# A change to a kernel

A Trainium2 kernel in raw Bass. Each change is traced through the code before it is run; then its result is given, and at the end why.

## The kernel

This version passes the check below. Parts that the changes do not touch are left out, as marked.

~~~python
import concourse.bass as bass
from concourse import mybir
from contextlib import ExitStack
def binary_conv_then_gated_ssm_block(
    nc: bass.Bass,
    x_d: bass.AP,
    conv_k_d: bass.AP,
    w1_d: bass.AP,
    w2_d: bass.AP,
    lsa_d: bass.AP,
    A_d: bass.AP,
    d_w_d: bass.AP,
# ... lines 13 to 20 left out
):
# ... lines 22 to 27 left out
    P = 128
    NB, H, W, C = x_d.shape
    HW = H * W
    NJ = C // P
    GS = C // 32
    RS = 16
    NS = H // RS
    SP = RS * W
    NT = SP // P
    TG = NT // 2
    TP = TG * P
    RT = TP // W
    HB = RT // 2 * W
# ... lines 41 to 46 left out
    KS, PAD = 7, 3
    NST = A_d.shape[1]
    NRED = w1_d.shape[2]
# ... lines 50 to 63 stand in the diff
        def sb(name, shape, dt=fp32):
            return ctx.enter_context(nc.sbuf_tensor(name, shape, dt))
        def pb(name, shape, dt=fp32):
            return ctx.enter_context(nc.psum_tensor(name, shape, dt))
        def sem(name):
            return ctx.enter_context(nc.semaphore(name))
        xt = sb("xt", [P, NJ, HW])
        stage = sb("stage", [P, 4 * SP])
        xin = [stage[:, b * SP:(b + 1) * SP].rearrange("p (t c) -> p t c", c=C) for b in range(3)]
        xm = [stage[:, 3 * SP + b * TP:3 * SP + (b + 1) * TP] for b in range(2)]
# ... lines 74 to 79 stand in the diff
        hsum = sb("hsum", [P, SP])
        squares = hsum[:, 0:SP // 2].bitcast(bf16)
        SQ = TP // 4
        srow = [hsum[:, SP // 2 + b * 2 * SQ:SP // 2 + (b + 1) * 2 * SQ].rearrange("p (a n) -> p a n", a=2)
                for b in range(2)]
        scratch = sb("scratch", [P, 4 * TP], fp16)
# ... lines 86 to 90 left out
        ident = sb("ident", [P, P])
# ... lines 92 to 109 left out
        par = sb("par", [P, NB, 2 * NJ])
# ... lines 111 to 115 left out
        psum = pb("psum", [P, 8 * 512])
        bank = [psum[:, b * 1024:(b + 1) * 1024] for b in range(4)]
# ... lines 118 to 125 left out
        out_strips = out_d.rearrange("b h w c -> b (h w) c")
        def strip(t, j, s):
            return t[:, j, s * SP:(s + 1) * SP]
        NU = H2 // RT
# ... lines 130 to 138 left out
        def banks(t, n):
            return t.rearrange("p (b n) -> p b n", n=512)[:, :, 0:n]
        class Steps:
            def __init__(self, eng, done, base):
                self.eng, self.done, self.base, self.n = eng, done, base, 0
            def __call__(self, ins):
                ins.then_inc(self.done, 1)
                self.n += 1
                self.eng.wait_ge(self.done, self.base + self.n)
        holds = sem("holds")
        def hold(eng, done, value):
            eng.wait_ge(done, value)
            eng.sem_inc(holds, 1)
        scol = sb("scol", [P, 6])
        dcol = sb("dcol", [P, 2])
        states = sb("states", [P, GI])
        lsa = sb("lsa", [H, KS * KS * 2])
# ... lines 156 to 161 stand in the diff
        x_in = [sem(f"x_in{b}") for b in range(3)]
        turned = sem("turned")
# ... lines 164 to 174 left out
        stored = [[sem(f"stored{u}_{j}") for j in range(NJ)] for u in range(NU)]
# ... lines 176 to 199 left out
        SIGN_STEPS = 2 * NJ + NJ * NU
# ... lines 201 to 212 left out
        def turns(b, ring, n):
            return (n + ring - 1 - b) // ring
        with nc.Block() as block:
            @block.sync
            def _(sp):
# ... lines 218 to 239 left out
                def max_out(i):
                    sp.wait_ge(rows_made, i + 1)
                    sp.dma_start(feat_d[1, i, :].rearrange("(b p) -> b p", p=P), pmax_rows[:, :]
                                 ).then_inc(feats_out, 16)
                for dst, src in ((kraw, conv_k_d), (w1, w1_d), (w2, w2_d), (gammas, gamma_d), (betas, beta_d)):
# ... lines 245 to 250 stand in the diff
                    for i in range(GI):
                        sp.dma_start(scol[i * NST:(i + 1) * NST, col:col + 1],
                                     src.rearrange("(n o) -> n o", o=1)).then_inc(p2_params, 16)
# ... lines 254 to 260 stand in the diff
                        sp.wait_ge(turned, i * NTILE + NTILE)
                        for p in range(3):
# ... lines 263 to 265 left out
                        sums_out(i - 2, NS - 1)
                    if channels:
# ... lines 268 to 273 stand in the diff
                        for c in range(4):
                            load_g(i - 1, c)
# ... lines 276 to 304 left out
                for b in range(2):
                    sp.wait_ge(sum_out[b], NB * 16 * turns(b, 2, NS) + 1)
            @block.gpsimd
            def _(pool):
                steps = Steps(pool, consts_made, 0)
                steps(nc.gpsimd.memset(ident[:, :], 0.0))
                steps(nc.gpsimd.affine_select(out=ident[:, :], in_=ident[:, :], compare_op=ALU.not_equal, fill=1.0,
                                              base=0, pattern=[[-1, P]], channel_multiplier=1))
                steps(nc.gpsimd.memset(groups[:, :], 1.0))
                view = groups[:, :].rearrange("p (g c) -> p g c", c=GS)
                steps(nc.gpsimd.affine_select(out=view, in_=view, compare_op=ALU.is_ge, fill=0.0,
                                              base=0, pattern=[[-GS, P // GS], [0, GS]], channel_multiplier=1))
                steps(nc.gpsimd.affine_select(out=view, in_=view, compare_op=ALU.is_ge, fill=0.0,
                                              base=GS - 1, pattern=[[GS, P // GS], [0, GS]], channel_multiplier=-1))
# ... lines 319 to 324 stand in the diff
                for b in range(2):
                    act.sem_inc(sum_out[b], 1)
                def evacuate(i, n, reuse):
# ... lines 328 to 333 left out
                    src = turned_ps(n)[:, 0:TP].rearrange("c (t p) -> c p t", t=TG)
# ... lines 335 to 351 left out
                def inverse_deviation(i):
                    act.wait_ge(var_made, i + 1)
                    nc.scalar.activation(st[:, 6, :], st[:, 5, :], ACT.Ln).then_inc(ln_made, 1)
                    act.wait_ge(ln_made, i + 1)
                    nc.scalar.activation(st[:, 7, :], st[:, 6, :], ACT.Exp, scale=-0.5).then_inc(rstd_made, 1)
# ... lines 357 to 451 left out
            def _(dve):
# ... lines 453 to 456 left out
                steps(nc.vector.tensor_scalar(kval[:, :, :], kval[:, :, :], -2.0, None, ALU.add))
                steps(nc.vector.tensor_reduce(border[:, :], kval[:, :, :], AX, ALU.add))
                steps(nc.vector.tensor_scalar(border[:, :], border[:, :], -HALF, None, ALU.mult))
# ... lines 460 to 465 stand in the diff
                def mean_of_x(i):
                    steps = Steps(dve, mean_steps, i * 2)
# ... lines 468 to 474 left out
                def make_signs(i, u, j):
                    base = i * SIGN_STEPS + (2 * NJ + NJ * u + j if u else 3 * j)
                    if u == 0:
                        row = signs[:, j, 0:1, 1:1 + W]
                        compare(row, (H2 - 1, H2), j, ALU.mult, PACK).then_inc(sign_steps, 1)
                        dve.wait_ge(sign_steps, base + 1)
# ... lines 481 to 483 left out
                        base = base + 2
                    r0 = u * RT
                    rows = signs[:, j, 1 + r0:1 + r0 + RT, 1:1 + W]
                    compare(rows, (H2 + r0, H2 + r0 + RT), j, ALU.mult, PACK).then_inc(sign_steps, 1)
                    dve.wait_ge(sign_steps, base + 1)
                    nc.vector.scalar_tensor_tensor(
                        rows, xt[:, j, r0 * W:(r0 + RT) * W].rearrange("p (h w) -> p h w", w=W),
                        mean0[:, j:j + 1], rows, ALU.is_ge, ALU.add).then_inc(signs_made, 1)
                def add_convolution(i, u, j):
                    k = 2 * u + j
                    b = k % 2
                    base = i * (3 * NU * NJ) + 3 * k
# ... lines 496 to 498 left out
                    dve.wait_ge(unpack_steps, base + 1)
                    nc.vector.tensor_tensor(packed[b], packed[b], low_p[b], ALU.subtract).then_inc(unpack_steps, 1)
# ... lines 501 to 509 left out
                def image_sums(i):
# ... lines 511 to 523 left out
                    dve.sem_inc(sums_made, 1)
                    assert steps.n == ST1
                def image_variance(i):
# ... lines 527 to 534 left out
                    dve.sem_inc(var_made, 1)
                    assert steps.n == ST2
                def attention_inputs(i):
# ... lines 538 to 547 left out
                    dve.sem_inc(fc_in_made, 1)
                    assert steps.n == ST3
                def gate_argument(i):
# ... lines 551 to 553 left out
                    dve.sem_inc(gexp_in, 1)
                    assert steps.n == ST5
                def image_gate(i):
                    steps = Steps(dve, st_steps, i * ST_STEPS + ST1 + ST2 + ST3 + ST5)
                    dve.wait_ge(gexp_made, i + 1)
                    steps(nc.vector.tensor_scalar(st[:, 13, :], st[:, 12, :], 1.0, None, ALU.add))
# ... lines 560 to 566 stand in the diff
                    assert steps.n == ST6
                def max_halves(i, c):
# ... lines 569 to 634 left out
            def _(pe):
# ... lines 636 to 769 left out
                for c in range(NP):
                    pe.wait_ge(averaged, (NB - 1) * NP + (c if c >= 9 else c - 1))
# ... lines 772 to 982 stand in the diff
                    k = min(IB, NB - b * IB)
                    out = s_bank[b // 2][0:H, (b % 2) * 512:(b % 2) * 512 + k * W]
                    for dw in range(KS):
                        for f in range(2):
# ... lines 987 to 1017 stand in the diff
                                        gate_rows[:, s * SP + b * BW:s * SP + (b + 1) * BW], start=True, stop=True)
            return last
# ... lines 1020 to 1026 left out
        arrived3 = [sem(f"arrived3_{s}") for s in range(NS)]
# ... lines 1028 to 1036 left out
        gate_ps3 = [banks(psum[:, b * 2048:(b + 1) * 2048], BW) for b in range(2)]
        U3, Q3 = 3, 4
        with nc.Block() as block:
# ... lines 1040 to 1051 stand in the diff
                step(NIT - 1, False)
            @block.tensor
            def _(pe):
                with pe.Fori(0, NIT) as it:
                    for n in range(NN):
                        pe.wait_ge(arrived3[n % NS], it * 64 + 32 * (n // NS + 1))
                        pe.wait_ge(u_made3, it * (2 * NN) + 2 * (n - 1) + U3)
                        broadcast_gate(gate_ps3[n % 2], n % NS).then_inc(spread3, 1)
            @block.scalar
            def _(act):
                act.sem_inc(squared3, Q3)
                with act.Fori(0, NIT) as it:
                    for n in range(NN):
                        for j in range(NJ):
                            act.wait_ge(u_made3, it * (2 * NN) + 2 * n + j + 1 + U3)
                            u = xc[n % 2][:, j, :]
                            nc.scalar.activation(u, u, ACT.Square,
                                                 accum_out=g2_p[:, j, n % NS:n % NS + 1]).then_inc(squared3, 1)
                act.wait_ge(bn_var, 1)
                nc.scalar.activation(bn[:, 4, :], bn[:, 3, :], ACT.Ln).then_inc(bn_ln, 1)
                act.wait_ge(bn_ln, 1)
                nc.scalar.activation(bn[:, 5, :], bn[:, 4, :], ACT.Exp, scale=-0.5).then_inc(bn_exp, 1)
            @block.vector
            def _(dve):
                dve.sem_inc(u_made3, U3)
# ... lines 1077 to 1111 left out
                dve.sem_inc(bn_var, 1)
# ... lines 1113 to 1117 left out
                scale, shift = bn[:, 6, :], bn[:, 7, :]
# ... lines 1119 to 1125 left out
        arrived4 = [sem(f"arrived4_{s}") for s in range(NS)]
# ... lines 1127 to 1133 left out
        written = [sem(f"written{b}") for b in range(2)]
        gate_ps4 = banks(psum[:, 0:2048], BW)
        out_ps = [psum[:, (4 + b) * 512:(5 + b) * 512] for b in range(4)]
# ... lines 1137 to 1142 stand in the diff
                for s in range(NS):
                    sp.sem_inc(arrived4[s], 32)
                def step(it, more):
# ... lines 1146 to 1155 stand in the diff
                        step(it, True)
                step(NIT - 1, False)
                for b in range(2):
                    sp.wait_ge(written[b], 16 * NS * NIT + W4)
            @block.tensor
            def _(pe):
                def spread(it, n, first=False):
                    pe.wait_ge(arrived4[n % NS], it * 64 + 32 * (n // NS + 1))
                    if not first:
                        pe.wait_ge(u_made4, it * (2 * NN) + 2 * n)
                    broadcast_gate(gate_ps4, n % NS).then_inc(spread4, 1)
                spread(0, 0, True)
                spread(0, 1)
                def step(it, more):
                    for n in range(NN):
                        if n + 2 < NN or more:
                            spread(it, n + 2)
                        pe.wait_ge(x2_made, it * (2 * NN) + 2 * (n + 1) + X4)
                        for k in range(TG):
                            if k != 3:
                                pe.wait_ge(staged, it * (NN * TG) + n * TG + (k if k > 3 else k + 1))
                            for v in range(2):
                                for j in range(NJ):
                                    block_in = slots[n % NS][:, j, :].rearrange("c (p t) -> c t p", t=NT)[:, 2 * k + v, :]
                                    last = nc.tensor.transpose(
                                        out_ps[k % 4][:, v * C + j * P:v * C + (j + 1) * P], block_in, ident[:, :])
                            last.then_inc(turned4, 1)
                step(0, True)
                if NIT > 2:
                    with pe.Fori(1, NIT - 1) as it:
                        step(it, True)
                step(NIT - 1, False)
            @block.scalar
            def _(act):
                act.sem_inc(staged, E4)
                for b in range(2):
                    act.sem_inc(written[b], W4)
                def relu(it, n):
                    h = n // NS % 2
                    for j in range(NJ):
                        act.wait_ge(u_made4, it * (2 * NN) + 2 * n + j + 1)
                        u = xc[n % 2][:, j, :]
                        nc.scalar.activation(u, u, ACT.Relu, bias=bn[:, 7, j:j + 1],
                                             scale=curs[:, h, NJ + j:NJ + j + 1]).then_inc(relu_made, 1)
# ... lines 1200 to 1245 left out
def kernel(**inputs):
# ... lines 1247 to 1250 left out
    C = a["x"].shape[3]
# ... lines 1252 to 1272 left out
        args.append(nc.dram_tensor(name, v.shape, mybir.dt.from_np(v.dtype), kind="ExternalInput").ap())
# ... lines 1274 to 1276 left out
~~~

## The check

Each version is built for the chip and then run in the instruction-level simulator with its race detector on. The run must end, and the outputs must be finite and agree with the reference within bounds. A version can fail by a data race, a semaphore race, a deadlock, NaN or inf, wrong values, a read of memory that it has not written, or a refusal by the build. The simulator fills memory that was never written with NaN and refuses most reads of bytes that still belong to an earlier tile.

## Change 1, to the kernel above

~~~diff
--- before.py
+++ after.py
@@ -50,14 +50,15 @@
     GI = min(P // NST, NB)
     NGRP = NB // GI
     NPQ = HW // P
-    TC = SP
+    TC = 1024
     NQB = -(-NT // 4)
     EPS = 1e-5
     assert HB * 2 == TP and NT % 2 == 0 and NB % GI == 0
     x1_d = nc.dram_tensor("x1_scratch", (NB, NJ, P, HW), fp32, kind="Internal").ap()
     feat_d = nc.dram_tensor("feat_scratch", (2, NB, HW), fp32, kind="Internal").ap()
-    ssm_d = nc.dram_tensor("ssm_scratch", (2, NB, HW), fp32, kind="Internal").ap()
-    y_d = nc.dram_tensor("y_scratch", (NB, HW), fp32, kind="Internal").ap()
+    ssm_d = nc.dram_tensor("ssm_scratch", (NGRP, 3, GI, HW), fp32, kind="Internal").ap()
+    y_d = nc.dram_tensor("y_scratch", (NGRP, 2 * GI, HW), fp32, kind="Internal").ap()
+    bands_d = nc.dram_tensor("bands_scratch", (H, KS * 2 * H), fp32, kind="Internal").ap()
     gate_d = nc.dram_tensor("gate_scratch", (3, NB, HW), bf16, kind="Internal").ap()
     ctx = ExitStack()
     with ctx:
@@ -74,6 +75,8 @@
         xc = [sb(f"xc{b}", [P, NJ, SP]) for b in range(2)]
         xg = [xc[b // 2][:, :, :].rearrange("p j n -> p (j n)")[:, b % 2 * SP:(b % 2 + 1) * SP].rearrange(
             "p (j n) -> p j n", j=NJ) for b in range(4)]
+        bands0 = xc[0][0:H, :, :].rearrange("p j n -> p (j n)")[:, 0:KS * 2 * H].rearrange(
+            "p (d k h) -> p d k h", d=KS, k=2)
         signs_raw = sb("signs", [P, NJ * HP * WP], bf16)
         signs = signs_raw[:, :].rearrange("p (j h w) -> p j h w", j=NJ, h=HP)
         border = sb("border", [P, NJ])
@@ -156,6 +159,9 @@
         shifts = sb("shifts", [H, H + KS - 1])
         params_in = sem("params_in")
         lsa_in = sem("lsa_in")
+        bands_out = sem("bands_out")
+        band_steps = sem("band_steps")
+        p2_consts = sem("p2_consts")
         p2_params = sem("p2_params")
         consts_made = sem("consts_made")
         taps_made = sem("taps_made")
@@ -245,6 +251,7 @@
                     sp.dma_start(dst[:], src).then_inc(params_in, 16)
                 for p in range(3):
                     load_x(0, p)
+                sp.dma_start(lsa[:, :], lsa_d.broadcast_to([H, KS * KS * 2])).then_inc(lsa_in, 16)
                 for p in range(3, NP):
                     load_next_x(0, p)
                 for src, col in ((A_d[0, :], 0), (B_w_d[:, 0], 1), (B_b_d, 2), (C_w_d[:, 0], 3), (C_b_d, 4)):
@@ -254,7 +261,8 @@
                 for src, col in ((d_w_d[0, :], 0), (d_b_d, 1)):
                     sp.dma_start(dcol[:, col:col + 1],
                                  src.rearrange("(n o) -> n o", o=1).broadcast_to([P, 1])).then_inc(p2_params, 16)
-                sp.dma_start(lsa[:, :], lsa_d.broadcast_to([H, KS * KS * 2])).then_inc(lsa_in, 16)
+                sp.wait_ge(band_steps, KS * 2 * KS)
+                sp.dma_start(bands_d, bands0.rearrange("p d k h -> p (d k h)")).then_inc(bands_out, 16)
                 def image(i):
                     more, channels = i + 1 < NB, i >= 1
                     if more:
@@ -268,6 +276,8 @@
                         for u in range(NU):
                             for j in range(NJ):
                                 sp.wait_ge(stored[u][j], i * 16)
+                        if i == 1:
+                            sp.wait_ge(bands_out, 16)
                         if i >= 2:
                             sp.wait_ge(maxed, (i - 1) * NP)
                             sp.wait_ge(summed, (i - 1) * NP)
@@ -319,6 +329,15 @@
                 steps(nc.gpsimd.memset(ones3[:, :], 1.0))
                 steps(nc.gpsimd.memset(signs_raw[:, :], HALF))
                 steps(nc.gpsimd.memset(over_c[:, :], 1.0 / C))
+                steps = Steps(pool, p2_consts, 0)
+                steps(nc.gpsimd.memset(shifts[:, :], 0.0))
+                steps(nc.gpsimd.affine_select(out=shifts[:, :], in_=shifts[:, :], compare_op=ALU.not_equal, fill=1.0,
+                                              base=PAD, pattern=[[-1, H + KS - 1]], channel_multiplier=1))
+                steps(nc.gpsimd.memset(states[:, :], 1.0))
+                steps(nc.gpsimd.affine_select(out=states[:, :], in_=states[:, :], compare_op=ALU.is_ge, fill=0.0,
+                                              base=0, pattern=[[-NST, GI]], channel_multiplier=1))
+                steps(nc.gpsimd.affine_select(out=states[:, :], in_=states[:, :], compare_op=ALU.is_ge, fill=0.0,
+                                              base=NST - 1, pattern=[[NST, GI]], channel_multiplier=-1))
             @block.scalar
             def _(act):
                 nc.scalar.preload_act_table_set("natural_log_exp_and_others")
@@ -460,6 +479,21 @@
                 for j in range(NJ):
                     for t in range(9):
                         steps(nc.vector.tensor_scalar(taps[:, j, t, :], ident[:, :], kval[:, j, t:t + 1], None, ALU.mult))
+                dve.wait_ge(lsa_in, 16)
+                dve.wait_ge(p2_consts, 2)
+                for dh in range(KS):
+                    for m in range(2 * KS):
+                        dw, k = divmod(m, 2)
+                        n, at = dh * 2 * KS + m, (dh * KS + dw) * 2 + k
+                        if dh == 0:
+                            ins = nc.vector.tensor_scalar(bands0[:, dw, k, :], shifts[:, 0:H], lsa[:, at:at + 1],
+                                                          None, ALU.mult)
+                        else:
+                            dve.wait_ge(band_steps, n - 2 * KS + 1)
+                            ins = nc.vector.scalar_tensor_tensor(
+                                bands0[:, dw, k, :], shifts[:, dh:dh + H], lsa[:, at:at + 1], bands0[:, dw, k, :],
+                                ALU.mult, ALU.add)
+                        ins.then_inc(band_steps, 1)
                 def sums_of_x(i):
                     dve.wait_ge(evacuated, i * NTILE + NTILE)
                     nc.vector.tensor_reduce(xsum[:, :], xsum_p[:, :, :], AX, ALU.add).then_inc(xsum_made, 1)
@@ -560,7 +594,7 @@
                     steps(nc.vector.reciprocal(st[:, 14, :], st[:, 13, :]))
                     steps(nc.vector.tensor_tensor(cur[:, 1, :], rs, st[:, 14, :], ALU.mult))
                     steps(nc.vector.tensor_scalar(cur[:, 0, :], m1, -1.0, None, ALU.mult))
-                    steps(nc.vector.tensor_copy(par[:, bass.ds(i, 1), :],
+                    steps(nc.vector.tensor_copy(par[:, bass.ds((i + 1) % NB, 1), :],
                                                 cur[:, :, :].rearrange("p (o a) j -> p o (a j)", o=1)))
                     steps(nc.vector.tensor_tensor(gbias[:, :], cur[:, 0, :], cur[:, 1, :], ALU.mult))
                     dve.sem_inc(gate_in, 1)
@@ -772,211 +806,241 @@
                     channel_sums(NB - 1, c)
                     blocks_back(NB - 1, c)
                 max_rows(NB - 1)
-        flat = xt[:, :, :].rearrange("p j n -> p (j n)")
-        def piece(k, n=SP, parts=P):
-            return flat[0:parts, k * SP:k * SP + n]
-        NQ = NB * NPQ
-        assert NQ <= SP and NB * W <= SP
-        pix = [piece(k, NQ) for k in range(5)]
-        scan_in = [[piece(3 * b + k, TC) for k in range(3)] for b in range(2)]
-        decay, bm, hs = ([piece(k + b, TC) for b in range(2)] for k in (6, 8, 10))
-        cm = [stage[:, 3 * SP:4 * SP], hsum]
-        yrow = [piece(12, TC, GI), piece(13, TC, GI)]
-        carry = sb("carry", [P, 1])
-        bands = stage[0:H, 0:KS * 2 * H].rearrange(
-            "p (d k h) -> p d k h", d=KS, k=2)
+        KP = P // NB
+        NQ = HW // KP
+        assert NQ * 4 <= 4 * SP and NQ <= SP
+        m_px, z_px, e_px, u_px = (stage[:, k * NQ:(k + 1) * NQ] for k in range(4))
+        l_px = hsum[:, 0:NQ]
+        R = GI * NST
+        KR = 3 * GI
+        hs = [stage[0:R, k * TC:(k + 1) * TC] for k in range(2)]
+        ND = 3
+        decay = [stage[0:R, (2 + k) * TC:(3 + k) * TC] for k in range(ND)]
+        yrow = [stage[0:2 * GI, (5 + k) * TC:(6 + k) * TC] for k in range(2)]
+        xcf = [xc[k][:, :, :].rearrange("p j n -> p (j n)") for k in range(2)]
+        NROW = 6
+        rows = [xcf[k // 3][:, k % 3 * TC:(k % 3 + 1) * TC] for k in range(NROW)]
+        w_dx, w_y = xcf[1][:, 3 * TC:3 * TC + KR], xcf[1][:, 3 * TC + 64:3 * TC + 64 + 2 * GI]
+        sel_dx = xcf[0][0:KR, 3 * TC:3 * TC + R]
+        w_dec = xcf[1][:, 3 * TC + 128:3 * TC + 128 + KR]
+        sel_dec = xcf[0][0:KR, 3 * TC + R:3 * TC + 2 * R]
         WQ = W + KS - 1
-        fpad = [xc[k][0:H, :, :].rearrange("p j n -> p (j n)")[:, 0:NB * WQ].rearrange("p (b w) -> p b w", w=WQ)
-                for k in range(2)]
-        s_out, y_in = (signs_raw[0:H, 2 * k * SP:2 * (k + 1) * SP].bitcast(fp32)[:, 0:NB * W] for k in range(2))
-        assert NB * WQ <= NJ * SP
-        split = stage[0:H, SP:3 * SP].bitcast(bf16)[:, 0:3 * NB * W].rearrange(
-            "p (k n) -> p k n", k=3)
-        p2_consts = sem("p2_consts")
+        GW = GI * W
+        signs32 = signs_raw[0:H, :].bitcast(fp32)
+        fpad = [signs32[:, k * NB * WQ:(k + 1) * NB * WQ].rearrange("p (b w) -> p b w", w=WQ) for k in range(2)]
+        s_out = signs32[:, 2 * NB * WQ:2 * NB * WQ + NB * W]
+        bands_flat = scratch[0:H, :].bitcast(fp32)[:, 0:KS * 2 * H]
+        bands = bands_flat.rearrange("p (d k h) -> p d k h", d=KS, k=2)
+        split = scratch[0:H, :].bitcast(bf16)[:, 0:3 * GW].rearrange("p (k n) -> p k n", k=3)
+        y_in = [hsum[0:H, k * GW:(k + 1) * GW] for k in range(2)]
+        order = list(range(NGRP))[::-1]
+        chunks = [(k, g, c0, min(TC, HW - c0)) for k, g in enumerate(order) for c0 in range(0, HW, TC)]
+        NC = len(chunks)
+        NCG = NC // NGRP
         feat_in = sem("feat_in")
         pads_made = sem("pads_made")
         conv_in = sem("conv_in")
+        bands_in = sem("bands_in")
+        weights_made = sem("weights_made")
+        sel_turned = sem("sel_turned")
+        sel_made = sem("sel_made")
         delta_steps = sem("delta_steps")
         delta_act = sem("delta_act")
-        delta_go = sem("delta_go")
-        delta_out = sem("delta_out")
-        chunk_in = [sem(f"chunk_in{b}") for b in range(2)]
+        ssm_out = [sem(f"ssm_out{g}") for g in range(NGRP)]
+        rows_in = [sem(f"rows_in{b}") for b in range(NROW)]
+        dec_made = sem("dec_made")
+        dx_made = sem("dx_made")
         decay_made = sem("decay_made")
-        cm_made = sem("cm_made")
-        bm_made = sem("bm_made")
-        scan_steps = sem("scan_steps")
-        hc_made = sem("hc_made")
+        scanned = sem("scanned")
         y_made = sem("y_made")
         y_evac = sem("y_evac")
         y_out = [sem(f"y_out{b}") for b in range(2)]
         y_back = sem("y_back")
-        band_steps = sem("band_steps")
+        y_steps = sem("y_steps")
+        y_sum = sem("y_sum")
+        y_sig = sem("y_sig")
         s_made = sem("s_made")
         s_sig = sem("s_sig")
-        split_steps = sem("split_steps")
         split_made = sem("split_made")
         gates_out = sem("gates_out")
-        NCH = HW // TC
-        s_bank = bank[2:4]
-        y_ps = banks(psum[0:GI, 0:4 * 512], TC // 4)
+        s_bank = bank[0:2]
+        dx_ps = bank[0:2]
+        dec_ps = bank[2]
+        sel_ps = bank[2]
+        y_ps = bank[3]
         IB = max(1, 512 // W)
         NSB = -(-NB // IB)
+        def halves_of(w):
+            return [(q, min(q + 512, w)) for q in range(0, w, 512)]
         with nc.Block() as block:
-            def store_y(sp, n):
-                g, c = divmod(n, NCH)
-                sp.wait_ge(y_evac, n + 1)
-                sp.dma_start(y_d[g * GI:(g + 1) * GI, c * TC:(c + 1) * TC], yrow[n % 2]).then_inc(y_out[n % 2], 16)
-            def evac_y(act, n):
-                act.wait_ge(y_made, n + 1)
-                if n >= 2:
-                    act.wait_ge(y_out[n % 2], 16 * (n // 2))
-                nc.scalar.activation(yrow[n % 2].rearrange("p (b n) -> p b n", b=4),
-                                     y_ps, ACT.Identity).then_inc(y_evac, 1)
             @block.sync
             def _(sp):
-                sp.dma_start(pix[0].rearrange("p (b q) -> p b q", b=NB),
-                             feat_d[0, :, :].rearrange("b (p q) -> p b q", p=P)).then_inc(feat_in, 16)
+                def store_px(k, t):
+                    for g in order:
+                        sp.dma_start(ssm_d[g, k, :, :].rearrange("i (k n) -> (i k) n", k=KP),
+                                     t[g * GI * KP:(g + 1) * GI * KP, :]).then_inc(ssm_out[g], 16)
+                def load_rows(n):
+                    k, g, c0, w = chunks[n]
+                    b = n % NROW
+                    if c0 == 0:
+                        sp.wait_ge(ssm_out[g], 48)
+                    if n >= NROW:
+                        sp.wait_ge(dx_made, n - NROW + 1)
+                    sp.dma_start(rows[b][0:KR, 0:w],
+                                 ssm_d[g, 0:3, :, c0:c0 + w].rearrange("k i t -> (k i) t")).then_inc(rows_in[b], 16)
+                def store_y(n):
+                    k, g, c0, w = chunks[n]
+                    sp.wait_ge(y_evac, n + 1)
+                    sp.dma_start(y_d[g, :, c0:c0 + w], yrow[n % 2][:, 0:w]).then_inc(y_out[n % 2], 16)
+                def load_y(k):
+                    done = (k + 1) * NCG
+                    for b in range(2):
+                        sp.wait_ge(y_out[b], 16 * turns(b, 2, done))
+                    if k >= 1:
+                        sp.wait_ge(split_made, k)
+                    for q in range(2):
+                        sp.dma_start(y_in[q].rearrange("h (b w) -> h b w", w=W),
+                                     y_d[order[k], q * GI:(q + 1) * GI, :].rearrange("b (h w) -> h b w", w=W)
+                                     ).then_inc(y_back, 16)
+                def store_gates(k):
+                    g = order[k]
+                    sp.wait_ge(split_made, k + 1)
+                    for q in range(3):
+                        sp.dma_start(gate_d[q, g * GI:(g + 1) * GI, :].rearrange("b (h w) -> h b w", w=W),
+                                     split[:, q, :].rearrange("h (b w) -> h b w", w=W)).then_inc(gates_out, 16)
+                sp.dma_start(m_px, feat_d[0, :, :].rearrange("b (k n) -> (b k) n", k=KP)).then_inc(feat_in, 16)
+                sp.dma_start(bands_flat, bands_d).then_inc(bands_in, 16)
                 sp.wait_ge(pads_made, 2)
                 for k in range(2):
                     sp.dma_start(fpad[k][:, :, PAD:PAD + W],
                                  feat_d[k, :, :].rearrange("b (h w) -> h b w", w=W)).then_inc(conv_in, 16)
-                sp.wait_ge(delta_go, 1)
-                for k, t in ((0, pix[4]), (1, pix[1])):
-                    sp.dma_start(ssm_d[k, :, :].rearrange("b (p q) -> p b q", p=P),
-                                 t.rearrange("p (b q) -> p b q", b=NB)).then_inc(delta_out, 16)
-                sp.wait_ge(delta_out, 32)
-                for g in range(NGRP):
-                    for c in range(NCH):
-                        n = g * NCH + c
-                        b = n % 2
-                        if n >= 2:
-                            sp.wait_ge(hc_made, n - 1)
-                        for k, src in ((0, feat_d[0]), (1, ssm_d[0]), (2, ssm_d[1])):
-                            rows = src[g * GI:(g + 1) * GI, c * TC:(c + 1) * TC].rearrange("i (o t) -> i o t", o=1)
-                            sp.dma_start(scan_in[b][k][0:GI * NST, :],
-                                         rows.broadcast_to([GI, NST, TC])).then_inc(chunk_in[b], 16)
-                        if n >= 1:
-                            store_y(sp, n - 1)
-                store_y(sp, NGRP * NCH - 1)
-                for b in range(2):
-                    sp.wait_ge(y_out[b], 16 * ((NGRP * NCH + 1 - b) // 2))
-                sp.dma_start(y_in.rearrange("h (b w) -> h b w", w=W),
-                             y_d.rearrange("b (h w) -> h b w", w=W)).then_inc(y_back, 16)
-                sp.wait_ge(split_made, 1)
-                for k in range(3):
-                    sp.dma_start(gate_d[k, :, :].rearrange("b (h w) -> h b w", w=W),
-                                 split[:, k, :].rearrange("h (b w) -> h b w", w=W)).then_inc(gates_out, 16)
-                sp.wait_ge(gates_out, 48)
-            @block.gpsimd
-            def _(pool):
-                steps = Steps(pool, p2_consts, 0)
-                steps(nc.gpsimd.memset(states[:, :], 1.0))
-                steps(nc.gpsimd.affine_select(out=states[:, :], in_=states[:, :], compare_op=ALU.is_ge, fill=0.0,
-                                              base=0, pattern=[[-NST, GI]], channel_multiplier=1))
-                steps(nc.gpsimd.affine_select(out=states[:, :], in_=states[:, :], compare_op=ALU.is_ge, fill=0.0,
-                                              base=NST - 1, pattern=[[NST, GI]], channel_multiplier=-1))
-                steps(nc.gpsimd.memset(shifts[:, :], 0.0))
-                steps(nc.gpsimd.affine_select(out=shifts[:, :], in_=shifts[:, :], compare_op=ALU.not_equal, fill=1.0,
-                                              base=PAD, pattern=[[-1, H + KS - 1]], channel_multiplier=1))
-                pool.wait_ge(p2_params, 16 * (5 * GI + 2))
-                for n in range(NGRP * NCH):
-                    b = n % 2
-                    pool.wait_ge(chunk_in[b], 48 * (n // 2 + 1))
-                    if n >= 2:
-                        pool.wait_ge(hc_made, n - 1)
-                    R = GI * NST
-                    nc.gpsimd.tensor_scalar(bm[b][0:R], scan_in[b][0][0:R], scol[0:R, 1:2], scol[0:R, 2:3],
-                                            ALU.mult, ALU.add).then_inc(bm_made, 1)
-                    nc.gpsimd.tensor_scalar(cm[b][0:R], scan_in[b][0][0:R], scol[0:R, 3:4], scol[0:R, 4:5],
-                                            ALU.mult, ALU.add).then_inc(cm_made, 1)
+                for k, t, n in ((2, l_px, 6), (1, u_px, 7), (0, e_px, 8)):
+                    sp.wait_ge(delta_steps, n)
+                    store_px(k, t)
+                for n in range(NROW):
+                    load_rows(n)
+                for n in range(NC):
+                    if n + NROW < NC:
+                        load_rows(n + NROW)
+                    if n >= 1:
+                        store_y(n - 1)
+                    if n == NCG + 1:
+                        load_y(0)
+                    if n == NCG + 8:
+                        store_gates(0)
+                store_y(NC - 1)
+                load_y(1)
+                store_gates(1)
+                sp.wait_ge(gates_out, 96)
             @block.scalar
             def _(act):
+                act.wait_ge(sel_turned, 1)
+                nc.scalar.activation(sel_dx, sel_ps[0:KR, 0:R], ACT.Identity).then_inc(sel_made, 1)
+                nc.scalar.activation(sel_dec, sel_ps[0:KR, R:2 * R], ACT.Identity).then_inc(sel_made, 1)
+                act.wait_ge(delta_steps, 2)
+                nc.scalar.activation(e_px, e_px, ACT.Exp).then_inc(delta_act, 1)
                 act.wait_ge(delta_steps, 3)
-                nc.scalar.activation(pix[3], pix[2], ACT.Exp, scale=-1.0).then_inc(delta_act, 1)
-                act.wait_ge(delta_steps, 4)
-                nc.scalar.activation(pix[2], pix[4], ACT.Ln).then_inc(delta_act, 1)
-                R = GI * NST
-                act.wait_ge(p2_params, 16 * (5 * GI + 2))
-                for n in range(NGRP * NCH):
-                    b = n % 2
-                    act.wait_ge(chunk_in[b], 48 * (n // 2 + 1))
-                    if n >= 2:
-                        act.wait_ge(hc_made, n - 1)
-                    nc.scalar.activation(decay[b][0:R], scan_in[b][1][0:R], ACT.Exp,
-                                         scale=scol[0:R, 0:1]).then_inc(decay_made, 1)
-                    if n >= 1:
-                        evac_y(act, n - 1)
-                evac_y(act, NGRP * NCH - 1)
+                nc.scalar.activation(l_px, u_px, ACT.Ln).then_inc(delta_act, 1)
                 act.wait_ge(s_made, NSB)
                 for b in range(NSB):
                     k = min(IB, NB - b * IB)
-                    act_last = nc.scalar.activation(s_out[:, b * IB * W:(b * IB + k) * W],
-                                                    s_bank[b // 2][0:H, (b % 2) * 512:(b % 2) * 512 + k * W],
-                                                    ACT.Sigmoid)
-                act_last.then_inc(s_sig, 1)
-                act.wait_ge(y_back, 16)
-                nc.scalar.activation(y_in, y_in, ACT.Sigmoid).then_inc(s_sig, 1)
+                    ins = nc.scalar.activation(s_out[:, b * IB * W:(b * IB + k) * W],
+                                               s_bank[b // 2][0:H, (b % 2) * 512:(b % 2) * 512 + k * W],
+                                               ACT.Sigmoid)
+                ins.then_inc(s_sig, 1)
+                def make_decay(n):
+                    w = chunks[n][3]
+                    act.wait_ge(dec_made, n + 1)
+                    if n >= ND:
+                        act.wait_ge(scanned, n - ND + 1)
+                    nc.scalar.activation(decay[n % ND][:, 0:w], dec_ps[0:R, 0:w], ACT.Exp,
+                                         scale=scol[0:R, 0:1]).then_inc(decay_made, 1)
+                def evac_y(n):
+                    w = chunks[n][3]
+                    act.wait_ge(y_made, n + 1)
+                    if n >= 2:
+                        act.wait_ge(y_out[n % 2], 16 * (n // 2))
+                    nc.scalar.activation(yrow[n % 2][:, 0:w], y_ps[0:2 * GI, 0:w], ACT.Identity).then_inc(y_evac, 1)
+                def sigmoid_y(k):
+                    act.wait_ge(y_sum, k + 1)
+                    nc.scalar.activation(y_in[0], y_in[0], ACT.Sigmoid).then_inc(y_sig, 1)
+                for n in range(NC):
+                    make_decay(n)
+                    if n >= 1:
+                        evac_y(n - 1)
+                    if n == NCG + 6:
+                        sigmoid_y(0)
+                evac_y(NC - 1)
+                sigmoid_y(1)
             @block.vector
             def _(dve):
-                steps = Steps(dve, pads_made, 0)
                 for k in range(2):
-                    steps(nc.vector.memset(fpad[k], 0.0))
+                    nc.vector.memset(fpad[k], 0.0).then_inc(pads_made, 1)
+                dve.wait_ge(p2_params, 16 * (5 * GI + 2))
+                for ins in (
+                        nc.vector.tensor_scalar(w_dx[:, 0:GI], states[:, :], scol[:, 1:2], None, ALU.mult),
+                        nc.vector.tensor_scalar(w_dx[:, GI:2 * GI], states[:, :], scol[:, 2:3], None, ALU.mult),
+                        nc.vector.tensor_scalar(w_y[:, 0:GI], states[:, :], scol[:, 3:4], None, ALU.mult),
+                        nc.vector.tensor_scalar(w_y[:, GI:2 * GI], states[:, :], scol[:, 4:5], None, ALU.mult),
+                        nc.vector.memset(w_dx[:, 2 * GI:3 * GI], 0.0),
+                        nc.vector.memset(w_dec[:, 0:2 * GI], 0.0),
+                        nc.vector.tensor_copy(w_dec[:, 2 * GI:3 * GI], states[:, :])):
+                    ins.then_inc(weights_made, 1)
                 dve.wait_ge(feat_in, 16)
-                dve.wait_ge(p2_params, 16 * (5 * GI + 2))
                 steps = Steps(dve, delta_steps, 0)
-                z, az, e, u = pix[1], pix[2], pix[3], pix[4]
-                steps(nc.vector.tensor_scalar(z, pix[0], dcol[:, 0:1], dcol[:, 1:2], ALU.mult, ALU.add))
-                steps(nc.vector.tensor_scalar(az, z, -1.0, None, ALU.mult))
-                steps(nc.vector.tensor_tensor(az, az, z, ALU.max))
+                steps(nc.vector.tensor_scalar(z_px, m_px, dcol[:, 0:1], dcol[:, 1:2], ALU.mult, ALU.add))
+                steps(nc.vector.scalar_tensor_tensor(e_px, z_px, -1.0, z_px, ALU.mult, ALU.min))
                 dve.wait_ge(delta_act, 1)
-                steps(nc.vector.tensor_scalar(u, e, 1.0, None, ALU.add))
+                steps(nc.vector.tensor_scalar(u_px, e_px, 1.0, None, ALU.add))
+                steps(nc.vector.scalar_tensor_tensor(e_px, u_px, -1.0, e_px, ALU.add, ALU.subtract))
                 dve.wait_ge(delta_act, 2)
-                steps(nc.vector.tensor_scalar(u, u, -1.0, 2.0 ** -24, ALU.add, ALU.max))
-                steps(nc.vector.reciprocal(u, u))
-                steps(nc.vector.tensor_tensor(u, u, e, ALU.mult))
-                steps(nc.vector.tensor_tensor(u, u, az, ALU.mult))
-                steps(nc.vector.scalar_tensor_tensor(u, z, 0.0, u, ALU.max, ALU.add))
-                steps(nc.vector.tensor_tensor(z, u, pix[0], ALU.mult))
-                dve.sem_inc(delta_go, 1)
-                dve.wait_ge(lsa_in, 16)
-                dve.wait_ge(p2_consts, 5)
-                for dh in range(KS):
-                    for m in range(2 * KS):
-                        dw, k = divmod(m, 2)
-                        n, at = dh * 2 * KS + m, (dh * KS + dw) * 2 + k
-                        if dh == 0:
-                            ins = nc.vector.tensor_scalar(bands[:, dw, k, :], shifts[:, 0:H], lsa[:, at:at + 1],
-                                                          None, ALU.mult)
-                        else:
-                            dve.wait_ge(band_steps, n - 2 * KS + 1)
-                            ins = nc.vector.scalar_tensor_tensor(
-                                bands[:, dw, k, :], shifts[:, dh:dh + H], lsa[:, at:at + 1], bands[:, dw, k, :],
-                                ALU.mult, ALU.add)
-                        ins.then_inc(band_steps, 1)
-                R = GI * NST
-                steps = Steps(dve, scan_steps, 0)
-                for n in range(NGRP * NCH):
-                    b = n % 2
-                    dx, h = bm[b][0:R], hs[b][0:R]
-                    dve.wait_ge(chunk_in[b], 48 * (n // 2 + 1))
-                    dve.wait_ge(bm_made, n + 1)
-                    steps(nc.vector.tensor_tensor(dx, dx, scan_in[b][2][0:R], ALU.mult))
+                steps(nc.vector.tensor_tensor(l_px, l_px, e_px, ALU.subtract))
+                steps(nc.vector.scalar_tensor_tensor(l_px, z_px, 0.0, l_px, ALU.max, ALU.add))
+                steps(nc.vector.tensor_tensor(u_px, l_px, m_px, ALU.mult))
+                steps(nc.vector.tensor_tensor(e_px, u_px, m_px, ALU.mult))
+                def scan(n):
+                    k, g, c0, w = chunks[n]
                     dve.wait_ge(decay_made, n + 1)
+                    dve.wait_ge(dx_made, n + 1)
                     if n >= 2:
                         dve.wait_ge(y_made, n - 1)
-                    steps(nc.vector.tensor_tensor_scan(h, decay[b][0:R], dx,
-                                                       0.0 if n % NCH == 0 else carry[0:R, :], ALU.mult, ALU.add))
-                    steps(nc.vector.tensor_copy(carry[0:R, :], h[:, TC - 1:TC]))
-                    dve.wait_ge(cm_made, n + 1)
-                    nc.vector.tensor_tensor(h, h, cm[b][0:R], ALU.mult).then_inc(hc_made, 1)
-                steps = Steps(dve, split_steps, 0)
-                dve.wait_ge(s_sig, 2)
-                steps(nc.vector.tensor_tensor(s_out, s_out, y_in, ALU.add))
-                steps(nc.vector.tensor_copy(split[:, 0, :], s_out))
-                steps(nc.vector.tensor_tensor(s_out, s_out, split[:, 0, :], ALU.subtract))
-                steps(nc.vector.tensor_copy(split[:, 1, :], s_out))
-                steps(nc.vector.tensor_tensor(s_out, s_out, split[:, 1, :], ALU.subtract))
-                nc.vector.tensor_copy(split[:, 2, :], s_out).then_inc(split_made, 1)
+                    if n >= 1:
+                        dve.wait_ge(scanned, n)
+                    nc.vector.tensor_tensor_scan(hs[n % 2][:, 0:w], decay[n % ND][:, 0:w], dx_ps[n % 2][0:R, 0:w],
+                                                 0.0 if c0 == 0 else hs[(n - 1) % 2][:, TC - 1:TC],
+                                                 ALU.mult, ALU.add).then_inc(scanned, 1)
+                YS = 7
+                def join_y(k):
+                    steps = Steps(dve, y_steps, k * YS)
+                    g = order[k]
+                    dve.wait_ge(y_back, 32 * (k + 1))
+                    y0 = y_in[0].rearrange("h (b w) -> h b w", w=W)
+                    steps(nc.vector.tensor_tensor(y0, y0, fpad[0][:, g * GI:(g + 1) * GI, PAD:PAD + W], ALU.mult))
+                    steps(nc.vector.tensor_tensor(y_in[0], y_in[0], y_in[1], ALU.add))
+                    dve.sem_inc(y_sum, 1)
+                def split_gate(k):
+                    steps = Steps(dve, y_steps, k * YS + 2)
+                    g = order[k]
+                    s = s_out[:, g * GW:(g + 1) * GW]
+                    if k == 0:
+                        dve.wait_ge(s_sig, 1)
+                    dve.wait_ge(y_sig, k + 1)
+                    if k >= 1:
+                        dve.wait_ge(gates_out, 48 * k)
+                    steps(nc.vector.tensor_tensor(s, s, y_in[0], ALU.add))
+                    steps(nc.vector.tensor_copy(split[:, 0, :], s))
+                    steps(nc.vector.tensor_tensor(s, s, split[:, 0, :], ALU.subtract))
+                    steps(nc.vector.tensor_copy(split[:, 1, :], s))
+                    steps(nc.vector.tensor_tensor(s, s, split[:, 1, :], ALU.subtract))
+                    nc.vector.tensor_copy(split[:, 2, :], s).then_inc(split_made, 1)
+                for n in range(NC):
+                    scan(n)
+                    if n == NCG + 5:
+                        join_y(0)
+                    if n == NCG + 7:
+                        split_gate(0)
+                join_y(1)
+                split_gate(1)
             @block.tensor
             def _(pe):
                 def convolve(b):
@@ -987,31 +1051,58 @@
                             last = nc.tensor.matmul(out, bands[:, dw, f, :], fpad[f][:, b * IB:b * IB + k, dw:dw + W],
                                                     start=dw == 0 and f == 0, stop=dw == KS - 1 and f == 1)
                     last.then_inc(s_made, 1)
-                pe.wait_ge(band_steps, KS * 2 * KS)
+                pe.wait_ge(weights_made, 7)
+                nc.tensor.transpose(sel_ps[0:KR, 0:R], w_dx, ident[:, :])
+                nc.tensor.transpose(sel_ps[0:KR, R:2 * R], w_dec, ident[:, :]).then_inc(sel_turned, 1)
+                pe.wait_ge(bands_in, 16)
                 pe.wait_ge(conv_in, 16 * 2)
-                R = GI * NST
-                for n in range(NGRP * NCH):
-                    pe.wait_ge(hc_made, n + 1)
+                for b in range(NSB):
+                    convolve(b)
+                pe.wait_ge(sel_made, 2)
+                pe.wait_ge(s_sig, 1)
+                def spread(n):
+                    k, g, c0, w = chunks[n]
+                    b = n % NROW
+                    pe.wait_ge(rows_in[b], 16 * (n // NROW + 1))
+                    if n >= 1:
+                        pe.wait_ge(decay_made, n)
+                    for q0, q1 in halves_of(w):
+                        last = nc.tensor.matmul(dec_ps[0:R, q0:q1], sel_dec, rows[b][0:KR, q0:q1],
+                                                start=True, stop=True)
+                    last.then_inc(dec_made, 1)
+                    if n >= 2:
+                        pe.wait_ge(scanned, n - 1)
+                    for q0, q1 in halves_of(w):
+                        last = nc.tensor.matmul(dx_ps[n % 2][0:R, q0:q1], sel_dx, rows[b][0:KR, q0:q1],
+                                                start=True, stop=True)
+                    last.then_inc(dx_made, 1)
+                def read_out(n):
+                    w = chunks[n][3]
+                    pe.wait_ge(scanned, n + 1)
                     if n >= 1:
                         pe.wait_ge(y_evac, n)
-                    for q in range(4):
-                        last = nc.tensor.matmul(y_ps[:, q, :], states[0:R, :],
-                                                hs[n % 2][0:R, q * (TC // 4):(q + 1) * (TC // 4)],
+                    for q0, q1 in halves_of(w):
+                        last = nc.tensor.matmul(y_ps[0:2 * GI, q0:q1], w_y, hs[n % 2][:, q0:q1],
                                                 start=True, stop=True)
                     last.then_inc(y_made, 1)
-                    if n < NSB:
-                        convolve(n)
+                spread(0)
+                for n in range(NC):
+                    if n + 1 < NC:
+                        spread(n + 1)
+                    read_out(n)
         NN = 2 * NS
         NIT = NB // 2
         assert NB % 2 == 0
-        slots = [flat[:, s * NJ * SP:(s + 1) * NJ * SP].rearrange("p (j n) -> p j n", j=NJ) for s in range(NS)]
+        slots = [xt[:, :, s * SP:(s + 1) * SP] for s in range(NS)]
         gate_rows = signs_raw[0:3, 0:NS * SP]
         BW = SP // 4
+        def load_gate(sp, arrived, i, s):
+            sp.dma_start(gate_rows[:, s * SP:(s + 1) * SP], gate_d[:, i, s * SP:(s + 1) * SP]
+                         ).then_inc(arrived[s], 16)
         def load_slot(sp, arrived, i, s):
             sp.dma_start(slots[s], x1_d[i, :, :, s * SP:(s + 1) * SP].rearrange("j c n -> c j n")
                          ).then_inc(arrived[s], 16)
-            sp.dma_start(gate_rows[:, s * SP:(s + 1) * SP], gate_d[:, i, s * SP:(s + 1) * SP]
-                         ).then_inc(arrived[s], 16)
+            load_gate(sp, arrived, i, s)
         def broadcast_gate(dst, s):
             for b in range(4):
                 last = nc.tensor.matmul(dst[:, b, :], ones3[:, :],
@@ -1040,12 +1131,13 @@
             @block.sync
             def _(sp):
                 for s in range(NS):
-                    load_slot(sp, arrived3, 0, s)
+                    sp.sem_inc(arrived3[s], 16)
+                    load_gate(sp, arrived3, NB - 1, s)
                 def step(it, more):
                     for n in range(NN):
                         if n < NS or more:
                             sp.wait_ge(u_made3, it * (2 * NN) + 2 * (n + 1) + U3)
-                            load_slot(sp, arrived3, it * 2 + n // NS + 1, n % NS)
+                            load_slot(sp, arrived3, it * 2 + n // NS, n % NS)
                 if NIT > 1:
                     with sp.Fori(0, NIT - 1) as it:
                         step(it, True)
@@ -1137,6 +1229,8 @@
         E4, W4, X4 = 3, 1, 2
         def place(it, h):
             return (2 * it + h - 1) % NB if isinstance(it, int) else it * 2 + h - 1
+        def image_at(it, h):
+            return (2 * it + h - 2) % NB if isinstance(it, int) else it * 2 + h - 2
         with nc.Block() as block:
             @block.sync
             def _(sp):
@@ -1146,10 +1240,10 @@
                     for n in range(NN):
                         h, s = divmod(n, NS)
                         sp.wait_ge(staged, it * (NN * TG) + (n + 1) * TG + E4)
-                        sp.dma_start(out_strips[place(it, h), s * SP:(s + 1) * SP, :].rearrange("(p t) c -> p t c", t=NT),
+                        sp.dma_start(out_strips[image_at(it, h), s * SP:(s + 1) * SP, :].rearrange("(p t) c -> p t c", t=NT),
                                      outs[n % 2][:, :, :]).then_inc(written[n % 2], 16)
                         if n < NS or more:
-                            load_slot(sp, arrived4, place(it, h + 1), s)
+                            load_slot(sp, arrived4, image_at(it, h + 1), s)
                 step(0, True)
                 if NIT > 2:
                     with sp.Fori(1, NIT - 1) as it:
~~~

### Trace

1. The diff, in order.
   - Header: `TC = 1024`; `ssm_d`, `y_d` regrouped; new `bands_d`.
   - `bands0` is a view of `xc[0]`; one new semaphore, `bands_out`, while `band_steps` and `p2_consts` move up.
   - Setup: the `lsa` load moves earlier, the band build moves to phase 1, `bands_d` is stored, with a `bands_out` wait at image 1.
   - Pool: `shifts` and `states` move to setup.
   - `par` is written at `(i + 1) % NB`.
   - Phase 2 is rewritten: pixel tiles in `stage`/`hsum`, rows in `xc`, PSUM banks reassigned, matmul broadcast, 1024-wide scan, gates per group.
   - `slots` are views of `xt`; phase 3 starts from the image left in `xt`; phase 4 uses `image_at`.

2. Sizes. The `k != 3` special case over `TG`, with `NT = W/8`, fits TG=7: NT=14, W=H=112, SP=1792, HW=12544. `gates_out` ending at 96 and `load_y(1)` give NGRP=2; taking NST=16 gives GI=8, NB=16, R=128, KR=24, KP=8. These sizes are inferred, since the input lines are left out. NQ=1568, and 4·1568=6272 is within the 7168 columns of `stage`. Chunks per group are 12 of 1024 and one of 256, so NCG=13 and NC=26. The seven 1024-wide tiles fill `stage` exactly.

3. Is the band build safe in phase 1? `bands0` covers columns 0..1567 of `xc[0]`. Its update waits `n - 2 * KS + 1`, the increment of the same cell's previous trip. The store waits 98, and loads at `i == 1` wait `bands_out` 16. `lsa` is issued before the loads that wait on turned tiles, and Pool's two `shifts` steps depend on nothing in this chain, so no circular wait appears in the printed lines.

4. Are small regions disjoint? Rows use columns 0..3071 of each `xc`. `w_dx`, `w_y`, `w_dec` start at 3072, 3136 and 3200 in `xc[1]`; the two selectors take 3072..3327 in `xc[0]`. `bands_flat` is 1568 fp32 in a 1792-fp32 `scratch`. `split` overwrites it only after `s_sig`, hence after convolution. The memsets of `fpad` precede its loads through `pads_made` 2. These close.

5. PSUM. Convolution uses `bank[0:2]`, and PE waits `s_sig` before `dx_ps` reuses them. The selectors use `bank[2]`, and `sel_made` 2 precedes `dec_ps`. Spread n waits `decay_made` n before rewriting `dec_ps`, and `scanned` n-1 before rewriting `dx_ps[n % 2]`. `y_ps` in `bank[3]` waits `y_evac` n. For n=25 the width is 256, one matmul each. The Trainium skill's PSUM page calls for guarding by bank and quadrant; these waits do that.

6. Scan recurrence. Scan 1 waits `scanned` 1 and takes column 1023 of `hs[0]`; scan 13 has c0=0 and starts from 0.0. Scan n waits `y_made` n-1, so `read_out(n-2)` has released its `hs` slot. Decay 3 waits `scanned` 1 before reusing slot 0. `rows[b]` is reloaded after `dx_made` n-5, which follows the decay matmul too.

7. Arithmetic. e = exp(-|z|), u = 1+e, and the correction (u-1)-e is subtracted from ln(u), a rounding-sized term. Rows 0, 1, 2 are delta·m², delta·m and delta. `w_dx` applies B_w and B_b to rows 0 and 1; `w_dec` selects row 2. y is recovered as m·y0 + y1. The values agree with the old formulation.

8. Pixel tiles against recurrent tiles in `stage`. Columns: m 0..1567, z 1568..3135, e 3136..4703, u 4704..6271. New users: `hs` 0..2047, `decay[0]` 2048..3071, `decay[1]` 3072..4095, `decay[2]` 4096..5119, `yrow[0]` 5120..6143, `yrow[1]` 6144..7167. The u and e tiles are sources of DMAs:
   `for g in order:` … `t[g * GI * KP:(g + 1) * GI * KP, :]` … `.then_inc(ssm_out[g], 16)`.
   With `order` = [1, 0], the last store is e for group 0, reading partitions 0..63, columns 3136..4703.

9. Question: what makes `decay[1]` wait for that store? `load_rows(0)` has g=1, c0=0 and waits `ssm_out[1]` 48, which covers group 1 only. `load_rows(1)` to `load_rows(5)` have c0 above 0 and wait nothing. PE spread 1 waits `rows_in[1]` 16 and `decay_made` 1. ACT decay 1 waits `dec_made` 2; n=1 is below ND, so no `scanned` wait. It then writes all 128 partitions of columns 3072..4095. That overlaps the group-0 e source at 3136..4095 on partitions 0..63.

10. `ssm_out[0]` is first waited by `load_rows(13)`, at loop trip n=7. `load_rows(7)` and earlier are issued without it, and decay 1 depends on nothing beyond `rows_in[1]`. The old code had `sp.wait_ge(delta_out, 32)` over all stores before any chunk; that wait is gone.

11. Does issue order on the SP queue close it? The row loads are issued behind the store. The Trainium skill's DMA page says completion is not FIFO per issuing engine, a DMA being split over k SDMA engines. Within one engine and queue, a later completion implies earlier reads finished. The group-0 store has 64 rows on both sides, so k=16. The row load has 24 rows on the destination, so k is at most 12. Engines 12 to 15 of the store are not covered by `rows_in[1]`. No semaphore orders this read before ACT's write.

12. The same gap meets `decay[2]` (columns 4096..5119, both e and u) and `yrow[0]` on partitions 0..15 over u. `y_in` in `hsum` is safe: `load_y(0)` is issued at n=14, after trip 7's wait on `ssm_out[0]`.

13. Gates. `split_gate(1)` waits `gates_out` 48 and `store_gates(1)` waits `split_made` 2, so the count of 48 can only come from `store_gates(0)`. `load_y(1)` waits `split_made` 1, after `y_in` is consumed.

14. Image order. Phase 3 starts with image 15 left in `xt`, whose parameters sit at `par` position 0. Step loads then bring images 0..14. Phase 4 opens with image 14, and `image_at(0,0)` is (-2)%16=14 while `place` is 15, matching the shift. `arrived3` totals 32 from `sem_inc` 16 plus the gate load's 16.

15. Weighing. The arithmetic, PSUM traffic, waits and rotation close. One unordered pair remains: the DMA read of e (and u) for group 0 against ACT writes into `decay[1]`, `decay[2]` and `yrow[0]`. The early write is possible on legal schedules, and a detector working from semaphores should report it. The doubt is whether the detector credits same-queue DMA order. The forecast is a data race in phase 2, before wrong values could show.

Verdict before the run: it fails with a data race (chance of passing: 35 in 100).

### Result

The version failed with a data race.

~~~text
RaceCondition: Single-core race (core 0)
WRITE(stage) without proper synchronization with prior op READ(stage) that updates ssm_out0 to 48, but this WRITE only waited on ssm_out0 >= 32. The prior op is SDMA packets on HWDGE queue of SP (qSPDynamicHW) engines 0,1,2,3,4,5,6,7,8,9,10,11,12,13,14,15 (#844 on engine 0).
Prior Instruction I-25934 :  SP DMACopy out=[dt.float32@ssm_scratch_set:[[1568, 64], [1, 1568]]] in=[dt.float32@stage_set+3136:[[7168, 64], [1, 1568]]] queue=qSPDynamicHW mode=Copy oob_is_err=True cce_op=AluOpType.bypass single_packet=False ant_dge_precooked=False  update:S[ssm_out0]+=16
Current Instruction I-26070 : ACT Activation wait:S[dec_made]>=2 out=[dt.float32@stage_set+3072:[[7168, 128], [1, 1024]]] in=[dt.float32@psum_set+2048:[[4096, 128], [1, 1024]], 0, dt.float32@scol_set:[[6, 128], [1, 1]], 0] func=ActivationFunctionType.Exp  update:S[decay_made]++1
~~~

## Trying a fix

Step 9 found this fault: the prior read at `stage+3136`, 64 partitions, is group 0's e store; the write at `stage+3072` behind `dec_made` 2 is `decay[1]`. ACT must wait for `ssm_out[0]` 48 there; its later `decay[2]` and `yrow` writes then follow.

~~~diff
--- before.py
+++ after.py
@@ -952,4 +952,6 @@
                     w = chunks[n][3]
                     act.wait_ge(dec_made, n + 1)
+                    if n == 1:
+                        act.wait_ge(ssm_out[order[1]], 48)
                     if n >= ND:
                         act.wait_ge(scanned, n - ND + 1)
~~~

All three group-0 stores end before `decay[1]`, and ACT's queue carries that order to `decay[2]` and both `yrow` tiles. Group 1 is already covered through `load_rows(0)`. Three increments make exactly 48, all from stores that need only `delta_steps`, so no cycle arises. The remaining risk is a later fault in phase 3 or 4, or values out of bounds, which this early stop hid; the printed waits there recount correctly. Chance of passing: 82 in 100.

The patched version passed the check.

The run confirms the wait in `make_decay`; the patched version was not run on a chip. It cures the fault and undoes no line of the change. It gives up the overlap of `decay[1]` and ACT's later work with group 0's e store; decay 0 keeps its overlap. "ACT must wait" is too strict: a PE wait in `spread(1)` before the decay matmuls would order the write too.

## Why change 1 failed

The DMA page's rule decides: the full count on a DMA's own semaphore shows that all of it has completed, and nothing orders DMAs across engines. Before the change, the single `delta_out` wait covered every store.

On a chip, though no run shows it, the row load uses at most 12 engines, so at least four of the store's engines stay unordered and could store decay values as e.

The trace in hindsight. Steps 9 to 11 decided it.

Step 12 is false in "(columns 4096..5119, both e and u)" and in its claim about "`yrow[0]` on partitions 0..15 over u". Group 0's l and u stores precede group 1's e store, and all use 16 engines. Each engine's semaphore write lands after its earlier writes, so `ssm_out[1]` 48 implies `ssm_out[0]` at least 32: u is ordered. Only e, columns 4096..4703, is exposed in `decay[2]`. Step 15 repeats the error: "(and u)" and "`yrow[0]`". For the same reason step 9 is false in "which covers group 1 only": that count also covers group 0's l and u stores. It does not cover group 0's e store, so the rest of step 9 stands.

Step 2's inferred sizes agree with the message. The result settles step 15's doubt: queue order did not save the pair.

To carry over. When per-group completion waits replace one wait for all stores, check whether buffers written after the first group's wait overlap the source of another group's later store. Count which stores the awaited semaphore really covers, engine by engine.
